# A change to a kernel

A Trainium2 kernel in raw Bass. Each change is traced through the code before it is run; then its result is given, and at the end why.

## The inputs

From the reference program:

~~~python
kernel_name = 'mk_gnn_resnorm_d4_gnn_r32_6cab62'
~~~

The reference program's inputs, by name, type and shape:

~~~text
x: float32 [3125, 16]
src: int32 [103125]
dst: int32 [103125]
edge_attr_16: float32 [103125, 16]
edge_type_8: int32 [103125]
edge_type_90: int32 [103125]
edge_weight: float32 [103125]
L0_gnn_weight: float32 [16]
L0_gnn_self_loop_weight: float32 []
L1_gnn_W_l: float32 [16, 16]
L1_gnn_b_l: float32 [16]
L1_gnn_W_r: float32 [16, 16]
L2_gnn_edge_emb: float32 [8, 256]
L2_gnn_w_ih: float32 [48, 16]
L2_gnn_w_hh: float32 [48, 16]
L2_gnn_b_ih: float32 [48]
L2_gnn_b_hh: float32 [48]
L3_gnn_Ws: float32 [16, 16]
L3_gnn_Wa: float32 [1, 48]
L3_gnn_weight: float32 [30, 16, 16]
L3_gnn_w_comp: float32 [90, 30]
~~~

## The kernel

This version passes the check below. Parts that the changes do not touch are left out, as marked.

~~~python
import concourse.bass as bass
from concourse import mybir
from contextlib import ExitStack
NODES, EDGES, D = 3125, 103125, 16
P = 128
HI = -(-NODES // P)
GROUPS = 5
BLOCKS = HI // GROUPS
SPAN = BLOCKS * P
PADDED = HI * P
TILES = -(-EDGES // P)
T = 13
FULL = EDGES // (P * T) * T
TAIL = EDGES - FULL * P
BATCHES = TILES // T
TURNS = BATCHES // 2
TYPES, RELS, BASES = 8, 90, 30
PARTS = 3
ROW3 = D + 1
CUT = 30
COLS = [PARTS * D + 1, PARTS * D, PARTS * D, PARTS * 2 * D]
STRIDE = [256, 256, 256, 512]
BANKS = [3, 3, 3, 5]
STAGES = 8
EPS = 1e-5
BY_DMA = [5, 5, 8, 8]
PICKS = [T - n for n in BY_DMA]
PICKED = max(PICKS)
TYPED = PICKS[2]
PICK_BANKS = [2, 2, 1, 1]
PICK_STEP = [128, 128, 80, 80]
CODES = [1, 1, 2, 2]
GD = GROUPS * D
STEP2 = -(-NODES * 2 * P * T // EDGES)
STEP1 = STEP2 // 2
MARGIN = (P - STEP1) // 2
SPREAD = MARGIN + PADDED + 1
class Steps:
    def __init__(self, sem):
        self.sem, self.base, self.at, self.turn = sem, 0, 0, None
    def mark(self, ins):
        ins.then_inc(self.sem, 1)
        self.at += 1
    def value(self):
        return self.base + self.at + (0 if self.turn is None else self.turn)
def gnn_kernel(nc, a, tables, out):
    fp32, bf16, fp16, i32 = mybir.dt.float32, mybir.dt.bfloat16, mybir.dt.float16, mybir.dt.int32
    ALU, ACT, AX = mybir.AluOpType, mybir.ActivationFunctionType, mybir.AxisListType
    assert BATCHES * T == TILES and TURNS * 2 == BATCHES and BLOCKS * GROUPS == HI
    with ExitStack() as ctx:
        def sb(name, shape, dt=fp32):
            return ctx.enter_context(nc.sbuf_tensor(name, shape, dt))
        def sem(name):
            return ctx.enter_context(nc.semaphore(name))
        rows = [sb(f"row_number{k}", [P, TILES]) for k in range(3)]
        code = sb("code", [P, TILES])
        in_group = sb("in_group", [P, TILES, GROUPS], bf16)
        edge_w = sb("edge_w", [P, TILES])
        attr = sb("attr", [P, TILES, D])
        attr_score = sb("attr_score", [P, TILES])
        row_ring = sb("row_ring", [P, 2, T], i32)
        code_ring = sb("code_ring", [P, 2, T])
        gathered_rows = sb("gathered_rows", [P, 2, T, ROW3])
        onehot = sb("onehot", [P, 2, T, BLOCKS * P], bf16)
        moving = sb("moving", [P, 2, T * GROUPS * COLS[3]], bf16)
        score = sb("score", [P, T])
        attr_tmp = sb("attr_tmp", [P, T, D])
        message = sb("message", [P, T, 2 * D])
        rest = sb("rest", [P, T, 2 * D])
        room = onehot[:].rearrange("p q t c -> p (q t c)")
        names = ("src", "dst", "type8", "type90", "start", "dst_f", "dst_a", "src_a", "src_code", "window")
        first = {n: room[:, 2 * k * TILES:2 * (k + 1) * TILES].bitcast(i32 if k < 5 else fp32) for k, n in enumerate(names)}
        edge_i, starts = first, first["start"]
        dst_f, dst_a, src_a, src_code, window = (first[n] for n in names[5:])
        lookup = room[:, 0:2 * GROUPS * PICKED * P].rearrange("p (q j e) -> p q j e", q=2, j=GROUPS)
        near_onehot = room[:, 2 * GROUPS * PICKED * P:(2 * GROUPS * PICKED + 2 * T) * P].rearrange("p (q t c) -> p q t c", q=2, t=T)
        code_all = moving[:, :, 0:PICKED * P].bitcast(fp16)
        masked = moving[:, 0, PICKED * P:PICKED * P + 2 * PICKED * GD].bitcast(fp32)
        at = PICKED * P + 2 * PICKED * GD
        product = moving[:, 0, at:at + 2 * TYPED * D * D].bitcast(fp32)
        type_all = moving[:, 1, PICKED * P:(PICKED + 2 * TYPED) * P].bitcast(fp16).rearrange("p (q e) -> p q e", q=2)
        at = (PICKED + 2 * TYPED) * P
        type_lookup = moving[:, 1, at:at + 2 * TYPED * P].rearrange("p (q e) -> p q e", q=2)
        at += 2 * TYPED * P
        distance = moving[:, 1, at:at + T * P]
        gates = moving[:, 0, 0:2 * HI * 4 * D].bitcast(fp32).rearrange("p (h c) -> p h c", h=HI)
        type_f = [moving[:].rearrange("p q c -> p (q c)")[:, 2 * k * TILES:2 * (k + 1) * TILES].bitcast(fp32) for k in range(2)]
        source_x = sb("source_x", [P, TYPED, D])
        source_tmp = sb("source_tmp", [P, TYPED, D])
        type_raw = [sb("emb_rows", [TYPES, D * D]), sb("wrel_by_rel", [RELS, D * D])]
        type_rest = sb("type_rest", [RELS, D * D])
        type_parts = [sb("emb_parts", [TYPES, PARTS, D * D], bf16), sb("wrel_parts", [RELS, PARTS, D * D], bf16)]
        spread = sb("spread", [P, SPREAD])
        xparts = sb("xparts", [P, BLOCKS, PARTS, GD], bf16)
        fold = sb("fold", [2 * PARTS * D, 2 * D])
        fold1 = sb("fold1", [COLS[0], D + 1])
        block_code = sb("block_code", [P, GROUPS])
        bounds = sb("bounds", [P, 2])
        ones = sb("ones", [P, 1])
# ... lines 100 to 116 left out
        count_i = sb("count_i", [P, BLOCKS * P], i32)
        count = sb("count", [P, BLOCKS * P], fp16)
        zeros = sb("zeros", [P, 512], bf16)
        eps = sb("eps", [P, 1])
# ... lines 121 to 138 left out
        sums = ctx.enter_context(nc.psum_tensor("sums", [P, 5 * 512], fp32))
        nodes = ctx.enter_context(nc.psum_tensor("nodes", [P, 3, 512], fp32))
# ... lines 141 to 187 left out
        matrices_ready = sem("matrices_ready")
        matrices_taken = sem("matrices_taken")
        lookup_ready = sem("lookup_ready")
        picked = sem("picked")
# ... lines 192 to 195 left out
        near_step = sem("near_step")
        far_step = sem("far_step")
        def sums_of(layer):
            return sums[:, 0:BLOCKS * STRIDE[layer]].rearrange("p (j c) -> p j c", j=BLOCKS)
        def by_group(t):
            return t.rearrange("p (a j) d -> p j a d", j=BLOCKS)
        def part_of(layer, lo):
            c = COLS[layer]
            return sums_of(layer)[:, :, 0:GROUPS * c].rearrange("p j (a c) -> p j a c", a=GROUPS)[:, :, :, lo:lo + D]
        x = cat[:, :, 0:D]
        XPOSE = -(-HI // 4)
        GATES = -(-HI // 8)
# ... lines 208 to 213 left out
        def picked_rows(layer, q):
            at, n, step = 512 * PICK_BANKS[layer] * q, PICKS[layer], PICK_STEP[layer]
            return sums[:, at:at + n * step].rearrange("p (t c) -> p t c", t=n)[:, :, 0:GD]
        matrices = sums[:, 1024:1024 + TYPED * D * D]
        def window_sums(q, c):
            return nodes[0:c, q, 0:P]
        def folded(h, d):
            at = 512 * (h // T) + d * (h % T) if d == 2 * D else d * h
            return sums[:, at:at + d]
        def bank(name):
            return nodes[:, fill_no[name] % 3, :]
        def four(g):
            return range(4 * g, min(4 * g + 4, HI))
        block = ctx.enter_context(nc.Block())
        @block.sync
        def _(sp):
            def load_edges(tile, name, s, width=1):
                sp.dma_start(tile[:, 0:FULL * width], a[name]).then_inc(s, 16)
                whole = TAIL // T
                sp.dma_start(tile[0:whole, FULL * width:TILES * width],
                             a[name + "_tail"][0:whole * T * width].rearrange("(p t) -> p t", p=whole)).then_inc(s, 16)
                sp.dma_start(tile[whole:whole + 1, FULL * width:(FULL + TAIL - whole * T) * width],
                             a[name + "_tail"][whole * T * width:TAIL * width].rearrange("(p t) -> p t", p=1)).then_inc(s, 16)
# ... lines 237 to 274 left out
            def send_codes(layer):
                n = PICKS[layer] * P
                def send(b, q):
                    at = b * (T * P) + BY_DMA[layer] * P
                    sp.dma_start(code_all[:, q, 0:n], tables["codes"][bass.ds(at, n)].partition_broadcast(P)).then_inc(code_all_ready[q], 16)
                    if CODES[layer] == 2:
                        at = at + (layer - 1) * TILES * P
                        sp.dma_start(type_all[:, q, 0:n], tables["codes"][bass.ds(at, n)].partition_broadcast(P)).then_inc(code_all_ready[q], 16)
# ... lines 283 to 312 left out
        def _(pool):
# ... lines 314 to 320 left out
            pool.reg_load(is_far, far[0:1, 0:1])
            def gather(layer, tiles, near):
                table = (a["x"], tables["rows1"], tables["rows2"], tables["rows3"])[layer]
                width = ROW3 if layer == 3 else D
                with pool.Fori(0, TURNS) as i:
                    for q in range(2):
                        pool.wait_ge(ring_ready, i * 2 + (layer * BATCHES + q + 1))
                        if near:
                            pool.wait_ge(taken, i * 2 + (layer * BATCHES + q + 1))
                        pool.sem_inc(pool_turn, 1)
                        for t in range(tiles):
                            nc.gpsimd.indirect_dma_start(
                                gathered_rows[:, q, t, 0:width], None, table,
                                bass.IndirectOffsetOnAxis(row_ring[:, q, t:t + 1], 0)).then_inc(gathered[layer][q], 16)
            for layer in range(4):
                if layer == 1:
                    pool.wait_ge(table1_saved, 16)
                if layer == 2:
                    pool.wait_ge(table2_saved, 16)
                if layer == 3:
                    for s in range(STAGES):
                        pool.wait_ge(table3_saved[s], 16 * len(range(s, HI, STAGES)))
                with pool.If_eq(is_far, 0):
                    gather(layer, BY_DMA[layer], True)
                with pool.Else():
                    gather(layer, T, False)
        @block.scalar
        def _(act):
            def evacuate(name, dst, src, done, value):
                act.wait_ge(filled, fill_no[name] + 1)
                nc.scalar.copy(dst, src).then_inc(done, 1)
                act.wait_ge(done, value)
                act.sem_inc(emptied[fill_no[name] % 3], 1)
            def transpose_out(step, rows, base):
                for g in range(XPOSE):
                    n = 128 * len(four(g))
                    evacuate(f"{step}_xpose{g}", catT[0:rows, 512 * g:512 * g + n],
                             bank(f"{step}_xpose{g}")[0:rows, 0:n], catT_ready, base + g + 1)
            near = Steps(near_act_step)
            def near_feed(layer):
                numbers = rows[max(0, layer - 1)]
                def fill(b, q):
                    near.mark(nc.scalar.copy(row_ring[:, q, :], numbers[:, bass.ds(b * T, T)]))
                    near.mark(nc.scalar.copy(code_ring[:, q, :], code[:, bass.ds(b * T, T)]))
                    act.wait_ge(near.sem, near.value())
                    act.sem_inc(ring_ready, 1)
                def windows(b, q):
                    act.wait_ge(added, b + (layer * BATCHES + 1))
                    for t in range(T):
                        last = nc.scalar.activation(distance[:, t * P:(t + 1) * P], count[:, 0:P], ACT.Abs,
                                                    bias=code_ring[:, q, t:t + 1], scale=-1.0)
                    near.mark(last)
                    act.wait_ge(near.sem, near.value())
                    nc.scalar.activation(near_onehot[:, q, :, :].rearrange("p t c -> p (t c)"), distance, ACT.Relu,
                                         bias=1.0, scale=-1.0).then_inc(windows_ready, 1)
                fill(0, 0)
                windows(0, 0)
                fill(1, 1)
                near.base, near.at = near.base + near.at, 0
                with act.Fori(0, TURNS - 1) as i:
                    near.turn = i * 6
                    for q in range(2):
                        windows(i * 2 + 1 + q, 1 - q)
                        act.wait_ge(gathered[layer][q], i * (16 * BY_DMA[layer]) + 16 * BY_DMA[layer])
                        fill(i * 2 + 2 + q, q)
                assert near.at == 6
                near.base, near.at, near.turn = near.base + 6 * (TURNS - 1), 0, None
                windows(BATCHES - 1, 1)
            def feed(layer):
                with act.If_eq(is_far, 0):
                    near_feed(layer)
                with act.Else():
                    far_feed(layer)
            def far_feed(layer):
                numbers = rows[max(0, layer - 1)]
                with act.Fori(0, TURNS) as i:
                    for q in range(2):
                        act.wait_ge(taken, i * 2 + (layer * BATCHES + q + 1))
                        nc.scalar.copy(row_ring[:, q, :], numbers[:, bass.ds(i * (2 * T) + q * T, T)]).then_inc(act_step, 1)
                        nc.scalar.copy(code_ring[:, q, :], code[:, bass.ds(i * (2 * T) + q * T, T)]).then_inc(act_step, 1)
                        act.wait_ge(act_step, i * 4 + (layer * 2 * BATCHES + 2 * q + 2))
                        act.sem_inc(ring_ready, 1)
            def root(k):
                act.wait_ge(var_ready, k)
                nc.scalar.activation(var[:], var[:], ACT.Sqrt, bias=eps[:], scale=1.0 / D).then_inc(std_ready, 1)
            evacuate("wrel", wrel_rows[:], bank("wrel")[0:RELS, 0:D * D], wrel_out, 1)
            def codes_out(k):
                last, n = TILES % P, -(-TILES // P) - 5
                evacuate(f"codes{k}_0", codesT[:, k, 0:4, :].rearrange("t c p -> t (c p)"), bank(f"codes{k}_0"), codesT_part, 2 * k + 1)
                b = bank(f"codes{k}_1")
                act.wait_ge(filled, fill_no[f"codes{k}_1"] + 1)
                nc.scalar.copy(codesT[:, k, 4:4 + n, :].rearrange("t c p -> t (c p)"), b[:, 0:n * P])
                nc.scalar.copy(codesT[0:last, k, 4 + n, :], b[0:last, n * P:(n + 1) * P]).then_inc(codesT_part, 1)
                act.wait_ge(codesT_part, 2 * k + 2)
                act.sem_inc(emptied[fill_no[f"codes{k}_1"] % 3], 1)
# ... lines 416 to 442 left out
            for h in range(HI):
                if h >= STAGES:
                    act.wait_ge(table3_saved[h % STAGES], 16 * (h // STAGES))
                for c in (0, 2) if h % 2 == 0 else (0,):
                    n += 1
                    evacuate(f"t3_rows{h}_{c}", table3[:, h % STAGES, c * CUT * ROW3:(c + 1) * CUT * ROW3],
# ... lines 449 to 452 left out
        def _(dve):
            step = Steps(dve_step)
            def link(ins):
                step.mark(ins)
                dve.wait_ge(step.sem, step.value())
            V = nc.vector
# ... lines 459 to 470 left out
            dve.wait_ge(iota_done, 2)
            V.tensor_copy(count[:], count_i[:])
            for j in range(BLOCKS):
                V.tensor_scalar(block_code[:, j:j + 1], diff[:, 0:1], -1.0, float(P * j), ALU.mult, ALU.add)
            link(V.tensor_scalar(ident[:], diff[:], 0.0, None, ALU.is_equal))
            dve.sem_inc(const_done, 1)
            n, m = 2 * PARTS * D, 2 * D
# ... lines 478 to 485 left out
            link(V.tensor_tensor(window, dst_f, starts, ALU.subtract))
            V.tensor_reduce(bounds[:, 0:1], window, AX.X, ALU.max)
            link(V.tensor_reduce(bounds[:, 1:2], window, AX.X, ALU.min))
            link(V.tensor_scalar(bounds[:, 0:1], bounds[:, 0:1], float(P), None, ALU.is_ge))
            link(V.scalar_tensor_tensor(bounds[:, 1:2], bounds[:, 1:2], 0.0, bounds[:, 0:1], ALU.is_lt, ALU.add))
            dve.sem_inc(bounds_ready, 1)
            def split_by_span(f, group, rest):
                link(V.tensor_scalar(group, f, float(SPAN), None, ALU.is_ge))
                for k in range(2, GROUPS):
                    link(V.scalar_tensor_tensor(group, f, float(SPAN * k), group, ALU.is_ge, ALU.add))
                link(V.scalar_tensor_tensor(rest, group, -float(SPAN), f, ALU.mult, ALU.add))
            dve.wait_ge(loaded["src"], 48)
            link(V.tensor_copy(rows[0][:], edge_i["src"]))
            split_by_span(rows[0][:], src_a, src_code)
            dve.sem_inc(edges_ready[2], 1)
            split_by_span(dst_f, dst_a, code[:])
            def empty(name, ins_of):
                dve.wait_ge(filled, fill_no[name] + 1)
                link(ins_of(bank(name)))
                dve.sem_inc(emptied[fill_no[name] % 3], 1)
# ... lines 506 to 508 left out
            dve.reg_load(is_far, far[0:1, 0:1])
            near, away = Steps(near_step), Steps(far_step)
            with dve.If_eq(is_far, 0):
                V.tensor_copy(code[:], window)
                for k in range(GROUPS):
                    V.tensor_scalar(in_group[:, :, k], src_a, float(k), None, ALU.is_equal)
            with dve.Else():
                for k in range(GROUPS):
                    V.tensor_scalar(in_group[:, :, k], dst_a, float(k), None, ALU.is_equal)
            link(V.tensor_copy(score[:, 0:1], eps[:]))
            dve.sem_inc(edges_ready[0], 1)
            dve.wait_ge(loaded["types"], 96)
            V.scalar_tensor_tensor(rows[1][:], rows[0][:], float(TYPES), edge_i["type8"], ALU.mult, ALU.add)
            link(V.scalar_tensor_tensor(rows[2][:], rows[0][:], float(RELS), edge_i["type90"], ALU.mult, ALU.add))
            dve.sem_inc(edges_ready[1], 1)
            V.tensor_copy(type_f[0], edge_i["type8"])
            link(V.tensor_copy(type_f[1], edge_i["type90"]))
            dve.sem_inc(types_ready, 1)
            dve.wait_ge(loaded["weights"], 16 * 16)
            link(V.tensor_copy(wa_wide[:], waT[:].unsqueeze(2).to_broadcast([D, 3, P])))
            dve.sem_inc(wide_ready, 1)
            V.tensor_tensor(gate_b[:, 0:2 * D], b_ih[:, 0:2 * D], b_hh[:, 0:2 * D], ALU.add)
# ... lines 531 to 535 left out
            for k, n in enumerate((TYPES, RELS)):
                raw = type_raw[k][:] if k == 0 else type_raw[k][:].rearrange("r (i o) -> r o i", i=D)
                left = type_rest[0:n, :]
                if k == 1:
                    left = left.rearrange("r (o i) -> r o i", i=D)
                part = [type_parts[k][:, m, :] if k == 0 else type_parts[k][:, m, :].rearrange("r (o i) -> r o i", i=D)
                        for m in range(PARTS)]
                link(V.tensor_copy(part[0], raw))
# ... lines 544 to 551 left out
            dve.sem_inc(picked_taken, 2)
            dve.sem_inc(matrices_taken, 1)
            dve.sem_inc(window_taken, 2)
            def tiles_of(b, lo=0, hi=T):
                return bass.ds(b * T + lo, hi - lo)
            def cut_message(layer, b, q, wait_rows, step, between, done):
                gap = [0]
                def link(ins):
                    step.mark(ins)
                    value = step.value()
                    between(gap[0])
                    gap[0] += 1
                    dve.wait_ge(step.sem, value)
                c, d = COLS[layer], 2 * D if layer == 3 else D
                par = parts[:, q, 0:T * c].rearrange("p (t c) -> p t c", t=T)
                msg = got = gathered_rows[:, q, :, 0:D]
                if layer == 2:
                    link(V.tensor_tensor(attr_tmp[:], attr[:, tiles_of(b), :],
                                         score_wide[:, 1, :].unsqueeze(1).to_broadcast([P, T, D]), ALU.mult))
                    step.mark(V.tensor_reduce(attr_score[:, tiles_of(b)], attr_tmp[:], AX.X, ALU.add))
                wait_rows()
                if layer == 0:
                    msg = message[:, :, 0:D]
                    link(V.tensor_tensor(msg, got, edge_w[:, tiles_of(b)].unsqueeze(2).to_broadcast([P, T, D]), ALU.mult))
                if layer == 3:
                    msg = message[:]
                    step.mark(V.tensor_tensor(score[:], gathered_rows[:, q, :, D], attr_score[:, tiles_of(b)], ALU.add))
                    link(V.tensor_copy(message[:, :, 0:D], got))
                    link(V.tensor_tensor(message[:, :, D:2 * D], got, score[:].unsqueeze(2).to_broadcast([P, T, D]), ALU.mult))
                link(V.tensor_copy(par[:, :, 0:d], msg))
                link(V.tensor_tensor(rest[:, :, 0:d], msg, par[:, :, 0:d], ALU.subtract))
                dve.sem_inc(taken, 1)
                link(V.tensor_copy(par[:, :, d:2 * d], rest[:, :, 0:d]))
                last = V.tensor_tensor(par[:, :, 2 * d:3 * d], rest[:, :, 0:d], par[:, :, d:2 * d], ALU.subtract)
                if done:
                    last.then_inc(done, 1)
                else:
                    link(last)
                return par
            def count_column():
                for q in range(2):
                    V.memset(parts[:, q, 0:T * COLS[0]].rearrange("p (t c) -> p t c", t=T)[:, :, COLS[0] - 1], 1.0)
            def loop_of(step, turns, body):
                step.base, step.at = step.base + step.at, 0
                probe = marks_of[body.layer_kind]
                with dve.Fori(0, turns) as i:
                    step.turn = i * probe
                    body(i)
                assert step.at == probe, (body.layer_kind, step.at)
                step.base, step.at, step.turn = step.base + turns * probe, 0, None
            def far_scatter(layer):
                c = COLS[layer]
                def turn(i):
                    for q in range(2):
                        b = i * 2 + q
                        now = b + (layer * BATCHES + 1)
                        dve.wait_ge(ring_ready, now)
                        dve.wait_ge(added, now)
                        for t in range(T):
                            V.tensor_scalar(onehot[:, q, t, :], count[:], code_ring[:, q, t:t + 1], None, ALU.is_equal)
                        par = cut_message(layer, b, q,
                                          lambda: dve.wait_ge(gathered[layer][q], i * (16 * T) + 16 * T), away,
                                          lambda n: None, None)
                        V.tensor_tensor(moving[:, q, 0:T * GROUPS * c].rearrange("p (t a c) -> p t a c", t=T, a=GROUPS),
                                        par.unsqueeze(2).to_broadcast([P, T, GROUPS, c]),
                                        in_group[:, tiles_of(b), :].unsqueeze(3).to_broadcast([P, T, GROUPS, c]),
                                        ALU.mult).then_inc(moving_ready, 1)
                if layer == 0:
                    count_column()
                turn.layer_kind = ("far", layer)
                loop_of(away, TURNS, turn)
                dve.wait_ge(sums_ready, layer + 1)
                step_ = away
                d = 2 * D if layer == 3 else D
                def link(ins):
                    step_.mark(ins)
                    dve.wait_ge(step_.sem, step_.value())
                for dst, lo in ((agg, 0), (agg2, D))[:2 if layer == 3 else 1]:
                    link(V.tensor_copy(by_group(dst[:]), part_of(layer, lo)))
                    for k in range(1, PARTS):
                        link(V.tensor_tensor(by_group(dst[:]), by_group(dst[:]), part_of(layer, lo + k * d), ALU.add))
                if layer == 0:
                    counts = sums_of(0)[:, :, 0:GROUPS * COLS[0]].rearrange("p j (a c) -> p j a c", a=GROUPS)[:, :, :, COLS[0] - 1]
                    link(V.tensor_copy(inv_count[:].rearrange("p (a j) -> p j a", j=BLOCKS), counts))
                dve.sem_inc(sums_taken, 1)
            def near_scatter(layer):
                c, by_dma, n = COLS[layer], BY_DMA[layer], PICKS[layer]
                per_load = 16 * CODES[layer]
                loads = sum(16 * k * TURNS for k in CODES[:layer])
                types = (TYPES, RELS)[layer - 2]
                lookups = BLOCKS + CODES[layer] - 1
                gaps = {0: 6, 1: 5, 2: 8, 3: 9}[layer]
                def link(ins):
                    near.mark(ins)
                    dve.wait_ge(near.sem, near.value())
                def look_up(b, q, turn, lo=0, hi=lookups):
                    if lo == 0 and hi:
                        dve.wait_ge(code_all_ready[q], turn * per_load + (loads + per_load))
                    for k in range(lo, hi):
                        if k < BLOCKS:
                            last = V.tensor_scalar(lookup[:, q, k, 0:n * P], code_all[:, q, 0:n * P],
                                                   block_code[:, k:k + 1], None, ALU.is_equal)
                        else:
                            last = V.tensor_scalar(type_lookup[0:types, q, 0:n * P], type_all[0:types, q, 0:n * P],
                                                   block_code[0:types, 0:1], None, ALU.is_equal)
                        if k == lookups - 1:
                            last.then_inc(lookup_ready, 1)
                def send(b, q, turn, following):
                    def some(k):
                        if following:
                            look_up(b + 2, q, turn + 1, -(-k * lookups // gaps), -(-(k + 1) * lookups // gaps))
                    def link(ins, k):
                        near.mark(ins)
                        value = near.value()
                        some(k)
                        dve.wait_ge(near.sem, value)
                    now = b + (layer * BATCHES + 1)
                    dve.wait_ge(picked, now)
                    mask = masked[:, 0:n * GD]
                    V.tensor_tensor(mask.rearrange("p (t a d) -> p t a d", t=n, a=GROUPS),
                                    picked_rows(layer, q).rearrange("p t (a d) -> p t a d", a=GROUPS),
                                    in_group[:, tiles_of(b, by_dma), :].unsqueeze(3).to_broadcast([P, n, GROUPS, D]),
                                    ALU.mult).then_inc(picked_taken, 1)
                    some(0)
                    dve.wait_ge(picked_taken, now + 2)
                    row = gathered_rows[:, q, by_dma:T, 0:D] if layer < 2 else source_x[:]
                    link(V.tensor_reduce(row, mask.rearrange("p (t a d) -> p t d a", t=n, a=GROUPS), AX.X, ALU.add), 1)
                    used = 2
                    if layer >= 2:
                        if layer == 3:
                            near.mark(V.tensor_tensor(source_tmp[:], source_x[:],
                                                      score_wide[:, 0, :].unsqueeze(1).to_broadcast([P, n, D]), ALU.mult))
                        dve.wait_ge(matrices_ready, b + ((layer - 2) * BATCHES + 1))
                        V.tensor_tensor(product.rearrange("p (t o i) -> p t o i", t=n, o=D),
                                        matrices.rearrange("p (t o i) -> p t o i", t=n, o=D),
                                        source_x[:].unsqueeze(2).to_broadcast([P, n, D, D]), ALU.mult).then_inc(matrices_taken, 1)
                        some(2)
                        dve.wait_ge(matrices_taken, b + ((layer - 2) * BATCHES + 2))
                        if layer == 3:
                            near.mark(V.tensor_reduce(gathered_rows[:, q, by_dma:T, D], source_tmp[:], AX.X, ALU.add))
                        link(V.tensor_reduce(gathered_rows[:, q, by_dma:T, 0:D],
                                             product.rearrange("p (t o i) -> p t o i", t=n, o=D), AX.X, ALU.add), 3)
                        used = 4
                    cut_message(layer, b, q, lambda: dve.wait_ge(gathered[layer][q], turn * (16 * by_dma) + 16 * by_dma), near,
                                lambda k: some(used + k), moving_ready)
                def add_window(b, q, turn):
                    dve.wait_ge(added, b + (layer * BATCHES + 3))
                    at = bass.ds(turn * STEP2 + q * STEP1, P)
                    V.tensor_tensor(spread[0:c, at], spread[0:c, at], window_sums(q, c), ALU.add).then_inc(window_taken, 1)
                part = [xparts[:, :, k, :].rearrange("p j (a d) -> p j a d", a=GROUPS) for k in range(PARTS)]
                link(V.tensor_copy(part[0], by_group(x)))
                link(V.tensor_tensor(by_group(square[:]), by_group(x), part[0], ALU.subtract))
                link(V.tensor_copy(part[1], by_group(square[:])))
                link(V.tensor_tensor(part[2], by_group(square[:]), part[1], ALU.subtract))
                if layer == 0:
                    count_column()
                look_up(0, 0, 0)
                look_up(1, 1, 0)
                send(0, 0, 0, True)
                send(1, 1, 0, True)
                def turn(i):
                    for q in range(2):
                        add_window(i * 2 + q, q, i)
                        send(i * 2 + 2 + q, q, i + 1, True)
                turn.layer_kind = ("near", layer)
                loop_of(near, TURNS - 2, turn)
                for q in range(2):
                    add_window(BATCHES - 4 + q, q, TURNS - 2)
                    send(BATCHES - 2 + q, q, TURNS - 1, False)
                add_window(BATCHES - 2, 0, TURNS - 1)
                dve.wait_ge(window_taken, (layer + 1) * BATCHES + 1)
                add_window(BATCHES - 1, 1, TURNS - 1)
                dve.wait_ge(window_taken, (layer + 1) * BATCHES + 2)
                dve.sem_inc(spread_ready, 1)
                dve.wait_ge(sums_ready, layer + 1)
                if layer == 3:
                    for k, dst in enumerate((agg, agg2)):
                        for lo, hi in ((0, T), (T, HI)):
                            b = sums[:, 512 * (lo // T):512 * (lo // T) + (hi - lo) * 2 * D]
                            link(V.tensor_copy(dst[:, lo:hi, :], b.rearrange("p (h d) -> p h d", d=2 * D)[:, :, k * D:(k + 1) * D]))
                else:
                    d = D + 1 if layer == 0 else D
                    b = sums[:, 0:HI * d].rearrange("p (h d) -> p h d", d=d)
                    link(V.tensor_copy(agg[:], b[:, :, 0:D]))
                    if layer == 0:
                        link(V.tensor_copy(inv_count[:], b[:, :, D]))
                dve.sem_inc(sums_taken, 1)
            marks_of = {("far", 0): 10, ("far", 1): 8, ("far", 2): 12, ("far", 3): 14,
                        ("near", 0): 10, ("near", 1): 8, ("near", 2): 14, ("near", 3): 20}
            def scatter(layer):
                with dve.If_eq(is_far, 0):
                    near_scatter(layer)
                with dve.Else():
                    far_scatter(layer)
            def wide(t, n=D):
                return t.unsqueeze(1).to_broadcast([P, HI, n])
            def each(t):
                return t.unsqueeze(2).to_broadcast([P, HI, D])
            def norm(layer, ready):
                link(V.tensor_reduce(mean[:], y[:], AX.X, ALU.add))
                link(V.tensor_scalar(mean[:], mean[:], 1.0 / D, None, ALU.mult))
                link(V.tensor_tensor(y[:], y[:], each(mean[:]), ALU.subtract))
                link(V.tensor_tensor(square[:], y[:], y[:], ALU.mult))
                V.tensor_reduce(var[:], square[:], AX.X, ALU.add).then_inc(var_ready, 1)
                dve.wait_ge(std_ready, layer + 1)
                link(V.reciprocal(mean[:], var[:]))
                link(V.tensor_tensor(x, y[:], each(mean[:]), ALU.mult))
                dve.sem_inc(cat_ready, 1)
            scatter(0)
            V.memset(spread[:], 0.0)
            link(V.tensor_scalar(inv_count[:], inv_count[:], 1.0, None, ALU.max))
            link(V.reciprocal(inv_count[:], inv_count[:]))
            link(V.tensor_tensor(agg[:], agg[:], wide(l0_w[:]), ALU.mult))
            link(V.scalar_tensor_tensor(agg[:], x, l0_self[:], agg[:], ALU.mult, ALU.add))
            link(V.tensor_tensor(agg[:], agg[:], x, ALU.add))
            link(V.tensor_scalar(agg[:], agg[:], 0.0, 1.0, ALU.max, ALU.min))
            link(V.tensor_tensor(y[:], agg[:], x, ALU.add))
            norm(0, 1)
            scatter(1)
            link(V.tensor_tensor(cat[:, :, D:2 * D], agg[:], each(inv_count[:]), ALU.mult))
            dve.sem_inc(cat_ready, 1)
            link(V.tensor_tensor(agg[:], x, wide(l1_b[:]), ALU.add))
# ... lines 774 to 782 left out
            for g in range(GATES):
                n = min(8, HI - 8 * g)
                empty(f"l2_gates{g}", lambda b: V.tensor_tensor(
                    gates[:, 8 * g:8 * g + n, :], b[:, 0:n * 4 * D].rearrange("p (h c) -> p h c", h=n),
                    gate_b[:].unsqueeze(1).to_broadcast([P, n, 4 * D]), ALU.add))
            dve.sem_inc(gate_in, 1)
            dve.wait_ge(gate_out, 1)
            link(V.tensor_scalar(gates[:, :, 0:2 * D], gates[:, :, 0:2 * D], 0.5, 0.5, ALU.mult, ALU.add))
            link(V.tensor_tensor(agg[:], gates[:, :, 0:D], gates[:, :, 3 * D:4 * D], ALU.mult))
            V.tensor_tensor(gates[:, :, 2 * D:3 * D], gates[:, :, 2 * D:3 * D], agg[:], ALU.add).then_inc(gate_in, 1)
            dve.wait_ge(gate_out, 2)
            new = gates[:, :, 2 * D:3 * D]
            link(V.tensor_tensor(agg[:], x, new, ALU.subtract))
            link(V.tensor_tensor(agg[:], agg[:], gates[:, :, D:2 * D], ALU.mult))
            link(V.tensor_tensor(agg[:], agg[:], new, ALU.add))
            link(V.tensor_tensor(y[:], agg[:], x, ALU.add))
            dve.wait_ge(wrel_loaded, 16)
            link(V.tensor_copy(wrel[:, :, D:ROW3], score_w[:].unsqueeze(1).to_broadcast([D, RELS, 1])))
            dve.sem_inc(wrel_ready, 1)
            norm(2, 5)
            n = 0
            for h in range(HI):
                if h >= STAGES:
                    dve.wait_ge(table3_saved[h % STAGES], 16 * (h // STAGES))
                for c in (1,) if h % 2 == 0 else (1, 2):
                    name = f"t3_rows{h}_{c}"
                    dve.wait_ge(filled, fill_no[name] + 1)
# ... lines 810 to 814 left out
            scatter(3)
            link(V.tensor_tensor(square[:], x, wide(score_wide[:, 2, :]), ALU.mult))
            link(V.tensor_reduce(mean[:], square[:], AX.X, ALU.add))
            link(V.tensor_tensor(agg[:], agg[:], each(mean[:]), ALU.mult))
            link(V.tensor_tensor(agg[:], agg[:], agg2[:], ALU.add))
            link(V.tensor_tensor(y[:], agg[:], x, ALU.add))
            norm(3, 6)
        @block.tensor
        def _(pe):
            def start(name):
                n = fill_no[name]
                if n >= 3:
                    pe.wait_ge(emptied[n % 3], n // 3)
                return bank(name)
            def transpose(step, rows):
                for g in range(XPOSE):
                    b = start(f"{step}_xpose{g}")
                    for k, h in enumerate(four(g)):
                        last = nc.tensor.transpose(b[0:rows, k * P:(k + 1) * P], cat[:, h, 0:rows], ident[:])
                    last.then_inc(filled, 1)
# ... lines 835 to 850 left out
            def near_scatter(layer):
                c, n = COLS[layer], PICKS[layer]
                def pick(b, q):
                    pe.wait_ge(lookup_ready, b + (layer * BATCHES + 1))
                    pe.wait_ge(picked_taken, b + (layer * BATCHES + 1))
                    for t in range(n):
                        for j in range(BLOCKS):
                            for k in range(PARTS):
                                last = nc.tensor.matmul(picked_rows(layer, q)[:, t, :], lookup[:, q, j, t * P:(t + 1) * P], xparts[:, j, k, :],
                                                        start=j == 0 and k == 0, stop=j == BLOCKS - 1 and k == PARTS - 1)
                    last.then_inc(picked, 1)
                def pick_matrices(b, q):
                    if layer < 2:
                        return
                    types = (TYPES, RELS)[layer - 2]
                    pe.wait_ge(matrices_taken, b + ((layer - 2) * BATCHES + 1))
                    for t in range(n):
                        for k in range(PARTS):
                            last = nc.tensor.matmul(matrices[:, t * D * D:(t + 1) * D * D], type_lookup[0:types, q, t * P:(t + 1) * P],
                                                    type_parts[layer - 2][:, k, :], start=k == 0, stop=k == PARTS - 1)
                    last.then_inc(matrices_ready, 1)
                def add(b, q):
                    pe.wait_ge(windows_ready, b + (layer * BATCHES + 1))
                    pe.wait_ge(window_taken, b + (layer * BATCHES + 1))
                    pe.wait_ge(moving_ready, b + (layer * BATCHES + 1))
                    for t in range(T):
                        last = nc.tensor.matmul(window_sums(q, c), parts[:, q, t * c:(t + 1) * c], near_onehot[:, q, t, :],
                                                start=t == 0, stop=t == T - 1)
                    last.then_inc(added, 1)
# ... lines 880 to 891 left out
                d = {0: D + 1, 3: 2 * D}.get(layer, D)
                f = fold[:] if layer == 3 else fold1[0:c, 0:d]
                for h in range(HI):
                    last = nc.tensor.matmul(folded(h, d), spread[0:c, MARGIN + h * P:MARGIN + (h + 1) * P], f,
                                            start=True, stop=True)
                last.then_inc(sums_ready, 1)
            def scatter(layer):
                if layer:
                    pe.wait_ge(sums_taken, layer)
                with pe.If_eq(is_far, 0):
                    near_scatter(layer)
                with pe.Else():
                    far_scatter(layer)
# ... lines 905 to 911 left out
            def codes(k, numbers):
                for g in range(2):
                    b = start(f"codes{k}_{g}")
                    for m, t in enumerate(range(4 * g * P, min(4 * (g + 1) * P, TILES), P)):
                        n = min(P, TILES - t)
                        last = nc.tensor.transpose(b[0:n, m * P:(m + 1) * P], numbers[:, t:t + n], ident[:])
                    last.then_inc(filled, 1)
# ... lines 919 to 954 left out
            for g in range(GATES):
                b = start(f"l2_gates{g}")
                for k, h in enumerate(range(8 * g, min(8 * g + 8, HI))):
                    last = nc.tensor.matmul(b[:, k * 4 * D:(k + 1) * 4 * D], catT[0:2 * D, h * P:(h + 1) * P], gate_w[:],
                                            start=True, stop=True)
# ... lines 960 to 971 left out
def kernel(**inputs):
# ... lines 973 to 978 left out
    def give(name, x):
        x = _np.ascontiguousarray(x)
        arrays[f"in_{name}"] = x
        given[name] = nc.dram_tensor(f"in_{name}", x.shape, _mybir.dt.from_np(x.dtype), kind="ExternalInput").ap()
# ... lines 983 to 1000 left out
    tables = {
        "wrel": nc.dram_tensor("wrel_flat", (RELS * D * D,), f32).ap(),
        "codes": nc.dram_tensor("edge_codes", (3 * TILES * P,), _mybir.dt.float16).ap(),
        "rows1": nc.dram_tensor("rows1", (PADDED, D), f32).ap(),
        "rows2": nc.dram_tensor("rows2", (PADDED * TYPES, D), f32).ap(),
        "rows3": nc.dram_tensor("rows3", (PADDED * RELS, ROW3), f32).ap(),
    }
    out = nc.dram_tensor("out_0", (NODES, D), f32, kind="ExternalOutput").ap()
# ... lines 1009 to 1012 left out
~~~

## The check

Each version is built for the chip and then run in the instruction-level simulator with its race detector on. The run must end, and the outputs must be finite and agree with the reference within bounds. A version can fail by a data race, a semaphore race, a deadlock, NaN or inf, wrong values, a read of memory that it has not written, or a refusal by the build. The simulator fills memory that was never written with NaN and refuses most reads of bytes that still belong to an earlier tile.

## Change 1, to the kernel above

~~~diff
--- before.py
+++ after.py
@@ -23,10 +23,11 @@
 BANKS = [3, 3, 3, 5]
 STAGES = 8
 EPS = 1e-5
-BY_DMA = [5, 5, 8, 8]
+BY_DMA = [5, 5, 7, 8]
 PICKS = [T - n for n in BY_DMA]
 PICKED = max(PICKS)
-TYPED = PICKS[2]
+TYPED = max(PICKS[2:])
+BY_ACT = [8, 8, T, T]
 PICK_BANKS = [2, 2, 1, 1]
 PICK_STEP = [128, 128, 80, 80]
 CODES = [1, 1, 2, 2]
@@ -64,6 +65,7 @@
         onehot = sb("onehot", [P, 2, T, BLOCKS * P], bf16)
         moving = sb("moving", [P, 2, T * GROUPS * COLS[3]], bf16)
         score = sb("score", [P, T])
+        own_codes = sb("own_codes", [P, 2, T])
         attr_tmp = sb("attr_tmp", [P, T, D])
         message = sb("message", [P, T, 2 * D])
         rest = sb("rest", [P, T, 2 * D])
@@ -366,12 +368,13 @@
                     act.sem_inc(ring_ready, 1)
                 def windows(b, q):
                     act.wait_ge(added, b + (layer * BATCHES + 1))
-                    for t in range(T):
+                    n = BY_ACT[layer]
+                    for t in range(n):
                         last = nc.scalar.activation(distance[:, t * P:(t + 1) * P], count[:, 0:P], ACT.Abs,
                                                     bias=code_ring[:, q, t:t + 1], scale=-1.0)
                     near.mark(last)
                     act.wait_ge(near.sem, near.value())
-                    nc.scalar.activation(near_onehot[:, q, :, :].rearrange("p t c -> p (t c)"), distance, ACT.Relu,
+                    nc.scalar.activation(near_onehot[:, q, 0:n, :].rearrange("p t c -> p (t c)"), distance[:, 0:n * P], ACT.Relu,
                                          bias=1.0, scale=-1.0).then_inc(windows_ready, 1)
                 fill(0, 0)
                 windows(0, 0)
@@ -593,7 +596,8 @@
                     V.memset(parts[:, q, 0:T * COLS[0]].rearrange("p (t c) -> p t c", t=T)[:, :, COLS[0] - 1], 1.0)
             def loop_of(step, turns, body):
                 step.base, step.at = step.base + step.at, 0
-                probe = marks_of[body.layer_kind]
+                kind, layer = body.layer_kind
+                probe = marks_of[body.layer_kind] + (2 if kind == "near" and BY_ACT[layer] < T else 0)
                 with dve.Fori(0, turns) as i:
                     step.turn = i * probe
                     body(i)
@@ -640,6 +644,10 @@
                 loads = sum(16 * k * TURNS for k in CODES[:layer])
                 types = (TYPES, RELS)[layer - 2]
                 lookups = BLOCKS + CODES[layer] - 1
+                by_act = BY_ACT[layer]
+                source, source_t = source_x[:, 0:min(n, TYPED), :], source_tmp[:, 0:min(n, TYPED), :]
+                prod = product[:, 0:n * D * D] if layer >= 2 else None
+                mats = matrices[:, 0:n * D * D] if layer >= 2 else None
                 gaps = {0: 6, 1: 5, 2: 8, 3: 9}[layer]
                 def link(ins):
                     near.mark(ins)
@@ -658,14 +666,19 @@
                             last.then_inc(lookup_ready, 1)
                 def send(b, q, turn, following):
                     def some(k):
+                        for t in range(by_act + k * (T - by_act) // gaps, by_act + (k + 1) * (T - by_act) // gaps):
+                            V.tensor_scalar(near_onehot[:, q, t, :], count[:, 0:P], own_codes[:, q, t:t + 1], None, ALU.is_equal)
                         if following:
                             look_up(b + 2, q, turn + 1, -(-k * lookups // gaps), -(-(k + 1) * lookups // gaps))
                     def link(ins, k):
                         near.mark(ins)
                         value = near.value()
-                        some(k)
+                        if k is not None:
+                            some(k)
                         dve.wait_ge(near.sem, value)
                     now = b + (layer * BATCHES + 1)
+                    if by_act < T:
+                        link(V.tensor_copy(own_codes[:, q, by_act:T], code[:, tiles_of(b, by_act)]), None)
                     dve.wait_ge(picked, now)
                     mask = masked[:, 0:n * GD]
                     V.tensor_tensor(mask.rearrange("p (t a d) -> p t a d", t=n, a=GROUPS),
@@ -674,23 +687,23 @@
                                     ALU.mult).then_inc(picked_taken, 1)
                     some(0)
                     dve.wait_ge(picked_taken, now + 2)
-                    row = gathered_rows[:, q, by_dma:T, 0:D] if layer < 2 else source_x[:]
+                    row = gathered_rows[:, q, by_dma:T, 0:D] if layer < 2 else source
                     link(V.tensor_reduce(row, mask.rearrange("p (t a d) -> p t d a", t=n, a=GROUPS), AX.X, ALU.add), 1)
                     used = 2
                     if layer >= 2:
                         if layer == 3:
-                            near.mark(V.tensor_tensor(source_tmp[:], source_x[:],
+                            near.mark(V.tensor_tensor(source_t, source,
                                                       score_wide[:, 0, :].unsqueeze(1).to_broadcast([P, n, D]), ALU.mult))
                         dve.wait_ge(matrices_ready, b + ((layer - 2) * BATCHES + 1))
-                        V.tensor_tensor(product.rearrange("p (t o i) -> p t o i", t=n, o=D),
-                                        matrices.rearrange("p (t o i) -> p t o i", t=n, o=D),
-                                        source_x[:].unsqueeze(2).to_broadcast([P, n, D, D]), ALU.mult).then_inc(matrices_taken, 1)
+                        V.tensor_tensor(prod.rearrange("p (t o i) -> p t o i", t=n, o=D),
+                                        mats.rearrange("p (t o i) -> p t o i", t=n, o=D),
+                                        source.unsqueeze(2).to_broadcast([P, n, D, D]), ALU.mult).then_inc(matrices_taken, 1)
                         some(2)
                         dve.wait_ge(matrices_taken, b + ((layer - 2) * BATCHES + 2))
                         if layer == 3:
-                            near.mark(V.tensor_reduce(gathered_rows[:, q, by_dma:T, D], source_tmp[:], AX.X, ALU.add))
+                            near.mark(V.tensor_reduce(gathered_rows[:, q, by_dma:T, D], source_t, AX.X, ALU.add))
                         link(V.tensor_reduce(gathered_rows[:, q, by_dma:T, 0:D],
-                                             product.rearrange("p (t o i) -> p t o i", t=n, o=D), AX.X, ALU.add), 3)
+                                             prod.rearrange("p (t o i) -> p t o i", t=n, o=D), AX.X, ALU.add), 3)
                         used = 4
                     cut_message(layer, b, q, lambda: dve.wait_ge(gathered[layer][q], turn * (16 * by_dma) + 16 * by_dma), near,
                                 lambda k: some(used + k), moving_ready)
~~~

### Trace

**Step 1. Hunks in order.**
- Constants: `BY_DMA[2]` goes 8→7, so `PICKS` = [8, 8, 6, 5]. `TYPED` goes 5→6, and `BY_ACT = [8, 8, 13, 13]` is new.
- `own_codes`, fp32 [P, 2, 13], is new.
- ACT `windows`: tiles 0..n-1 only, touching `distance` and `near_onehot[:, q, 0:n]`.
- `loop_of`: two more marks per turn for near layers 0 and 1.
- `near_scatter`: `by_act`, `source`, `source_t`, `prod`, `mats`, cut to n.
- `send`/`some`: DVE writes `near_onehot[:, q, 8:13]`. `link` accepts `k=None`. A copy from `code` into `own_codes` is added.
- Typed part of `send`: same operations on cut operands.

**Step 2. Does PSUM still hold layer 2?**
`matrices = sums[:, 1024:1024 + TYPED * D * D]` ends at 1024 + 6·256 = 2560, exactly the 5·512 columns of `sums`. Each matmul writes 256 columns from 1024 + 256t, so none crosses a 512 boundary. `picked_rows` for layer 2 starts at 512·q and spans 6·80 = 480 columns, with bank 0 for q=0 and bank 1 for q=1. The matrices take banks 2 to 4. The multiplication has `mats` in PSUM and `source` in SBUF, and the Trainium skill's PSUM page allows one PSUM tensor input to a VectorE instruction. The space is exactly full, with no overrun.

**Step 3. Do the views inside `moving` fit?**
Each half has 13·5·96 = 6240 elements. `PICKED` stays 8. Half 0: `masked` covers 1024..2304, and `product` covers 2304..2304+3072 = 5376. Half 1: `type_all` covers 1024..2560, `type_lookup` 2560..4096, and `distance` 4096..5760. All end before 6240. In layer 3, n=5 uses 640 of 768 elements per q in both typed views, and sender, lookup and matmul all slice from the same start. The views stay disjoint.

**Step 4. Does every consumer follow the new layer-2 split?**
Pool gathers `BY_DMA[2]` = 7 tiles per batch. ACT waits `i * (16 * BY_DMA[layer]) + 16 * BY_DMA[layer]`, and DVE waits `turn * (16 * by_dma) + 16 * by_dma`: 112 at turn 0, 1792 at turn 15, and on DVE alone 3472 at turn 30. Each is the full count of 7·16 per turn. `send_codes` begins at `BY_DMA[layer] * P` and sends 6·128 codes; only part of that function is printed, but these lines carry the length and start. The rows filled by reduction are `gathered_rows[:, q, 7:13, ...]`, six tiles, with the gather filling 0..6. In layer 3, `source` and `source_t` are five tiles of six, matching n=5, and `prod` and `mats` are 1280 columns. Without those cuts the rearrange with t=5 would not have matched; with them shapes agree. In layers 0 and 1, `source` is cut to six but never used there, and `prod` is None and unused.

**Step 5. Are all five extra tiles written before the consumer runs?**
Layer 0: gaps=6, `by_act + k * 5 // 6` gives bounds 8, 8, 9, 10, 11, 12, 13 for k=0..6. Calls are `some(0)`, `some(1)` at the row reduction, then four links in `cut_message` (message, first part, rest, second part) with used=2, giving k=2..5. Tiles 8..12 each appear once. Layer 1: gaps=5, bounds 8, 9, 10, 11, 12, 13, and three links give k=2..4. Again complete. For layers 2 and 3 the range is empty and ACT writes all 13. `near_onehot[:, q, 0:8]` merges to 1024 contiguous elements and matches `distance[:, 0:1024]`, freshly written.

The last such write is issued inside the link of the second part, before `last.then_inc(done, 1)` on `moving_ready`. Does that increment cover it? The skill states that the VectorE queue is strict FIFO and that the next operation does not start until the pipe empties. Its warning is that a same-engine read after write is not made safe by that; here the reader is PE, released by the completion of a later DVE instruction. PE's `add` waits `moving_ready >= b + (layer * BATCHES + 1)` as well as `windows_ready`. The link closes.

**Step 6. Is the slot free when DVE writes it?**
In the loop, `add_window(i * 2 + q, q, i)` waits `added >= b + 3`, two above the one that `windows(b)` awaits for `add(b-2)`. So ACT's wait at b+1 covers add(b-2), and DVE's at b+3 covers add(b). `send(b + 2, q)` then writes the same q. With i=0: add(0) done, then batch 2 writes slot 0. With i=15: add(30), then batch 32. At the tail, add_window(58, 0), then send(60, 0). At a layer's start, the previous layer ended with `add_window(BATCHES - 1, 1, ...)`. ACT writes tiles 0..7 of the slot at the same time, but the addresses are disjoint. In layer 2, ACT resumes all 13 after its `added` wait, whose PE matmuls had awaited the DVE writes.

**Step 7. What lived in those bytes before layer 0?**
`near_onehot` is room 10240..13568. Arrays there are `dst_a` (9672..11284), `src_a` (11284..12896) and part of `src_code` (12896..14508). Printed reads of the first two are on DVE, earlier in the same FIFO. `src_code` suggests an edge-code transposition on PE, whose call is left out. The first DVE write to the area follows `dve.wait_ge(picked, now)`, incremented by a PE pick after the codes have gone through PE, ACT and the DMA into `code_all`. PE matmuls complete in program order, so the wait covers earlier PE reads.

**Step 8. Are the new codes right and visible?**
`code[:, tiles_of(b, by_act)]` is ds(13b+8, 5), copied to `own_codes[:, q, 8:13]`. At b=61 it is 801..806, inside TILES=806. `code` holds `window`, from a copy followed by a waited link long before. `link(..., None)` marks and waits on that value before any later tile comparison, which is what a pointer scalar needs under the skill's stale-statistic warning. Reuse of slot q follows comparisons already ahead in the DVE FIFO. `is_equal` of `count[:, 0:P]` with the code gives the same 0/1 as Relu(1−|code−count|) for integers; an out-of-range code gives zeros both ways. The fp16 stream with an fp32 [P, 1] scalar is legal on VectorE, and output is bf16 in SBUF.

**Step 9. Do the marks agree?**
Layer 0 per send: own copy 1, row reduction 1, message links 4 = 6, twice 12 = 10+2. Layer 1: 5 twice = 10 = 8+2. Layer 2: reductions 2, plus attr link 1, attr mark 1, links 3 = 7, twice 14, unchanged. Layer 3: the source mark, score-column mark, two reductions and cut_message's six give 10, twice 20. The assertion holds, and `step.turn = i * probe` gives exact waits. ACT still marks 1+2 per batch, matching 6.

**Step 10. Could anything stall, or not fit?**
The added wait depends only on DVE's own copy. ACT has the same waits with fewer activations. No semaphore gains another engine. SBUF growth is 104 bytes for `own_codes` plus 64 each for `source_x` and `source_tmp`; the total cannot be formed from the printed allocations.

**Step 11. Forecast.**
No fault was found. The riskiest new access is DVE's write of `near_onehot[:, q, 8:13]` under PE's read. `dve.wait_ge(added, b + (layer * BATCHES + 3))` closes the reuse, and `moving_ready` on the later subtract closes the publication. The remaining doubt lies in unprinted allocations. The version is expected to pass.

Verdict before the run: it passes the check (chance of passing: 88 in 100).

### Result

The version passed the check.

## Why change 1 passed

A near version failed with a data race:

~~~text
RaceCondition: Single-core race (core 0)
WRITE(own_codes) without proper synchronization with prior op READ(own_codes) which is DVE instruction #100, but this WRITE is only synchronized with DVE instructions through #99.
Prior Instruction I-2232 : DVE TensorScalarPtr out=[dt.bfloat16@onehot_set+11776:[[16640, 128], [1, 128]]] in=[dt.float16@count_set:[[640, 128], [1, 128]], dt.float32@own_codes_set+12:[[13, 128], [1, 1]]] op0=AluOpType.is_equal reverse0=False op1=AluOpType.bypass reverse1=False apply_transpose=False is_tensor_scalar_addr=False is_scalar_tensor_tensor=False is_tensor_tensor_scan=False negate_second_output=False 
[cut]
~~~

From that version to this one:

~~~diff
--- before.py
+++ after.py
@@ -66,5 +66,5 @@
         moving = sb("moving", [P, 2, T * GROUPS * COLS[3]], bf16)
         score = sb("score", [P, T])
-        own_codes = sb("own_codes", [P, T])
+        own_codes = sb("own_codes", [P, 2, T])
         attr_tmp = sb("attr_tmp", [P, T, D])
         message = sb("message", [P, T, 2 * D])
@@ -668,5 +668,5 @@
                     def some(k):
                         for t in range(by_act + k * (T - by_act) // gaps, by_act + (k + 1) * (T - by_act) // gaps):
-                            V.tensor_scalar(near_onehot[:, q, t, :], count[:, 0:P], own_codes[:, t:t + 1], None, ALU.is_equal)
+                            V.tensor_scalar(near_onehot[:, q, t, :], count[:, 0:P], own_codes[:, q, t:t + 1], None, ALU.is_equal)
                         if following:
                             look_up(b + 2, q, turn + 1, -(-k * lookups // gaps), -(-(k + 1) * lookups // gaps))
@@ -679,5 +679,5 @@
                     now = b + (layer * BATCHES + 1)
                     if by_act < T:
-                        link(V.tensor_copy(own_codes[:, by_act:T], code[:, tiles_of(b, by_act)]), None)
+                        link(V.tensor_copy(own_codes[:, q, by_act:T], code[:, tiles_of(b, by_act)]), None)
                     dve.wait_ge(picked, now)
                     mask = masked[:, 0:n * GD]
~~~

The easiest place to break was reuse of `own_codes`. In layer 0 the last comparison, tile 12, is issued by `some(5)` after `value = near.value()` was taken. The following `dve.wait_ge(near.sem, value)` therefore covers the mark before that comparison, not the comparison itself. The next subtract increments `moving_ready`, on which DVE does not wait there.

The near version had `[P, T]`, so the next `send` overwrote the same codes. Its message shows this: the prior read I-2232 has `own_codes_set+12` and `onehot_set+11776`, which is 10240 + 12·128: slot 0, tile 12. The write was ordered only through DVE #99 and the read was #100. The overwriting copy is not printed; it is likely that of `send(1, 1, 0, True)`.

With `own_codes[:, q, by_act:T]` the next send writes the other slot. Its `link(V.tensor_copy(...), None)` marks that later copy and waits for it, and the copy completes behind the comparisons. Only then does send b+2 rewrite slot q.

The rule comes from the message: an overwrite by DVE of what DVE itself reads needs a wait or an explicit drain covering the earlier read; queue order alone did not count. The skill pages measure same-engine read after write, not this overwrite. How the near version would behave on a chip is not run.

The trace in hindsight. The outcome was right, but the decisive place was closed by a wrong cause. Step 8 says "Reuse of slot q follows comparisons already ahead in the DVE FIFO"; the near version had that same queue order and raced. The true protection is the second slot plus the waited copy of the intervening send.

Step 5's "the next operation does not start until the pipe empties" omits the skill's qualification that an operation not held starts earlier. Step 7's "earlier in the same FIFO" leans on the same queue order for `dst_a` and `src_a`; there the waited `link(V.tensor_copy(score[:, 0:1], eps[:]))` stands behind the printed reads and covers them.

Step 6 takes `added` as starting two ahead, which no printed line shows; step 7 rests on a left-out transposition. The pass settles, for the simulator, those two and step 10's unformed space total. The recounts of steps 2, 3, 4 and 9 hold.

To carry over. When a small buffer is rewritten each batch by the engine that also reads it, check that a wait or an explicit drain covering the last read precedes the rewrite; where a link captures its value before issuing filler work, that link's own wait does not cover the filler.
